# Startup order on the Scalar and Vector engines, and pass order with later waits inside the query projection

A Trainium2 kernel in raw Bass, reviewed for correctness before it was run.

## The reference

~~~python
import numpy as np
import jax
import jax.numpy as jnp
def _softmax(x, axis=-1):
    return jax.nn.softmax(x, axis=axis)
def _gelu(x):
    return jax.nn.gelu(x, approximate=True)
def _silu(x):
    return jax.nn.silu(x)
def _sigmoid(x):
    return jax.nn.sigmoid(x)
def _layernorm(x, axis=-1, eps=1e-05):
    m = jnp.mean(x, axis=axis, keepdims=True)
    v = jnp.var(x, axis=axis, keepdims=True)
    return (x - m) / jnp.sqrt(v + eps)
def _scatter_add(tgt, idx, src, axis=0):
    return tgt.at[idx].add(src)
def _segment_sum(src, seg, n):
    return jax.ops.segment_sum(src, seg, n)
kernel_name = 'mk_xattn_seq_d1_seqx_r4_e76003'
def setup_inputs(seed: int=0):
    np.random.seed(seed)
    _w = jnp.asarray
    def _rec_inputs():
        import jax
        import jax.numpy as jnp
        _rk = jax.random.key(seed)
        x = -0.0002928 + 1 * jax.random.normal(jax.random.fold_in(_rk, 1), (4, 1024, 256), jnp.float32)
        _lenS = 1024 - jax.random.randint(jax.random.fold_in(_rk, 7), (4,), 0, max(1, 1024 // 4) + 1, jnp.int32)
        _lenS2 = 64 - jax.random.randint(jax.random.fold_in(_rk, 8), (4,), 0, max(1, 64 // 4) + 1, jnp.int32)
        _ctx_1024P = jax.random.normal(jax.random.fold_in(_rk, 11), (4, 16, 256), jnp.float32)
        _ctx_1024c = jax.random.dirichlet(jax.random.fold_in(_rk, 511), 0.3 * jnp.ones((16,), jnp.float32), (4, 64))
        _ctx_1024t = jnp.einsum('bsk,bkd->bsd', _ctx_1024c, _ctx_1024P)
        _ctx_1024t = _ctx_1024t * jax.lax.rsqrt(jnp.mean(jnp.square(_ctx_1024t)) + 1e-12) * 0.953939
        ctx_1024 = -1.39393e-06 + 0.999914 * (_ctx_1024t + 0.3 * jax.random.normal(jax.random.fold_in(_rk, 611), (4, 64, 256), jnp.float32))
        _validS = jnp.arange(1024)[None, :] < _lenS[:, None]
        _validS2 = jnp.arange(64)[None, :] < _lenS2[:, None]
        _causal = jnp.tril(jnp.ones((1024, 1024), dtype=bool))
        mask_BxSxS2_ik1 = jnp.where(jnp.broadcast_to(_validS2[:, None, :], (4, 1024, 64)), 1, 0).astype(jnp.int32)
        return (x, ctx_1024, mask_BxSxS2_ik1)
    x, ctx_1024, mask_BxSxS2_ik1 = _rec_inputs()
    def _L0_xattn_setup():
        import jax, jax.numpy as jnp
        import numpy as np
        D_MODEL = 256
        NUM_HEADS = 16
        D_K = D_MODEL // NUM_HEADS
        LN_EPS = 1e-05
        def _split_heads(x):
            B, S, _ = x.shape
            return x.reshape(B, S, NUM_HEADS, D_K).transpose(0, 2, 1, 3)
        key = jax.random.key(seed)
        ks = jax.random.split(key, 16)
        B, SQ, SK = (2, 512, 512)
        s = 1.0 / np.sqrt(D_MODEL)
        inp = {'query': jax.random.normal(ks[0], (B, SQ, D_MODEL), jnp.float32), 'key': jax.random.normal(ks[1], (B, SK, D_MODEL), jnp.float32), 'value': jax.random.normal(ks[2], (B, SK, D_MODEL), jnp.float32), 'mask': jax.random.randint(ks[3], (B, SQ, SK), 0, 2, jnp.int32), 'w_q': jax.random.normal(ks[4], (D_MODEL, D_MODEL), jnp.float32) * s, 'b_q': jnp.zeros((D_MODEL,), jnp.float32), 'w_k': jax.random.normal(ks[5], (D_MODEL, D_MODEL), jnp.float32) * s, 'b_k': jnp.zeros((D_MODEL,), jnp.float32), 'w_v': jax.random.normal(ks[6], (D_MODEL, D_MODEL), jnp.float32) * s, 'b_v': jnp.zeros((D_MODEL,), jnp.float32), 'w_o': jax.random.normal(ks[7], (D_MODEL, D_MODEL), jnp.float32) * s, 'b_o': jnp.zeros((D_MODEL,), jnp.float32), 'ln_gamma': jnp.ones((D_MODEL,), jnp.float32), 'ln_beta': jnp.zeros((D_MODEL,), jnp.float32)}
        return inp
    _L0_xattn_all = _L0_xattn_setup()
    _L0_xattn_in = {k: v for k, v in _L0_xattn_all.items() if k in ('w_q', 'b_q', 'w_k', 'b_k', 'w_v', 'b_v', 'w_o', 'b_o', 'ln_gamma', 'ln_beta')}
    del _L0_xattn_all
    return {'x': x, 'ctx_1024': ctx_1024, 'mask_BxSxS2_ik1': mask_BxSxS2_ik1, 'L0_xattn_w_q': _L0_xattn_in['w_q'], 'L0_xattn_b_q': _L0_xattn_in['b_q'], 'L0_xattn_w_k': _L0_xattn_in['w_k'], 'L0_xattn_b_k': _L0_xattn_in['b_k'], 'L0_xattn_w_v': _L0_xattn_in['w_v'], 'L0_xattn_b_v': _L0_xattn_in['b_v'], 'L0_xattn_w_o': _L0_xattn_in['w_o'], 'L0_xattn_b_o': _L0_xattn_in['b_o'], 'L0_xattn_ln_gamma': _L0_xattn_in['ln_gamma'], 'L0_xattn_ln_beta': _L0_xattn_in['ln_beta']}
def reference(x, ctx_1024, mask_BxSxS2_ik1, L0_xattn_w_q, L0_xattn_b_q, L0_xattn_w_k, L0_xattn_b_k, L0_xattn_w_v, L0_xattn_b_v, L0_xattn_w_o, L0_xattn_b_o, L0_xattn_ln_gamma, L0_xattn_ln_beta):
    import jax
    import jax.numpy as jnp
    def _L0_xattn_ref(query, key, value, mask, w_q, b_q, w_k, b_k, w_v, b_v, w_o, b_o, ln_gamma, ln_beta):
        import jax, jax.numpy as jnp
        import numpy as np
        D_MODEL = 256
        NUM_HEADS = 16
        D_K = D_MODEL // NUM_HEADS
        LN_EPS = 1e-05
        def _split_heads(x):
            B, S, _ = x.shape
            return x.reshape(B, S, NUM_HEADS, D_K).transpose(0, 2, 1, 3)
        residual = query
        Q = _split_heads(jnp.einsum('bsd,ed->bse', query, w_q) + b_q)
        K = _split_heads(jnp.einsum('bsd,ed->bse', key, w_k) + b_k)
        V = _split_heads(jnp.einsum('bsd,ed->bse', value, w_v) + b_v)
        scores = jnp.einsum('bhqd,bhkd->bhqk', Q, K) / jnp.sqrt(jnp.float32(D_K))
        scores = jnp.where(mask[:, None, :, :] == 0, jnp.float32(-1000000000.0), scores)
        attn = jax.nn.softmax(scores, axis=-1)
        ctx = jnp.einsum('bhqk,bhkd->bhqd', attn, V)
        B, H, SQ, Dk = ctx.shape
        ctx = ctx.transpose(0, 2, 1, 3).reshape(B, SQ, D_MODEL)
        out = jnp.einsum('bsd,ed->bse', ctx, w_o) + b_o + residual
        mu = jnp.mean(out, axis=-1, keepdims=True)
        var = jnp.mean(jnp.square(out - mu), axis=-1, keepdims=True)
        out = (out - mu) * jax.lax.rsqrt(var + LN_EPS) * ln_gamma + ln_beta
        return out
    x = _L0_xattn_ref(x, ctx_1024, ctx_1024, mask_BxSxS2_ik1, L0_xattn_w_q, L0_xattn_b_q, L0_xattn_w_k, L0_xattn_b_k, L0_xattn_w_v, L0_xattn_b_v, L0_xattn_w_o, L0_xattn_b_o, L0_xattn_ln_gamma, L0_xattn_ln_beta)
    return x
_drawn_inputs = setup_inputs
def setup_inputs(seed=0):
    import zlib
    import numpy as np
    out = dict(_drawn_inputs(seed))
    spreads = {'L0_xattn_b_q': (0.0, 0.381),
     'L0_xattn_b_k': (0.0, 0.8),
     'L0_xattn_b_v': (0.0, 0.1),
     'L0_xattn_b_o': (0.0, 0.1),
     'L0_xattn_ln_gamma': (1.0, 0.2),
     'L0_xattn_ln_beta': (0.0, 0.1)}
    factors = {}
    for name, (base, spread) in spreads.items():
        noise = np.random.default_rng([zlib.crc32(name.encode()), seed]).standard_normal(out[name].shape)
        drawn = base * np.exp(spread * noise) if base else spread * noise
        out[name] = jnp.asarray(drawn.astype(out[name].dtype))
    for name, factor in factors.items():
        out[name] = (out[name] * factor).astype(out[name].dtype)
    return out
~~~

## The kernel before

This version passed the check below.

~~~python
from contextlib import ExitStack
import numpy as np
import concourse.bass as bass
from concourse import mybir
F32 = mybir.dt.float32
F32R = mybir.dt.float32r
I32 = mybir.dt.int32
ALU = mybir.AluOpType
ACT = mybir.ActivationFunctionType
AX_X = mybir.AxisListType.X
P = 128
BATCHES, QUERIES, KEYS, D = 4, 1024, 64, 256
HEADS = 16
DK = D // HEADS
CHUNK = 512
TILES = CHUNK // P
PER_BATCH = QUERIES // CHUNK
CHUNKS = BATCHES * PER_BATCH
PAIRS = HEADS // 2
PC = D // P
QB = 8
QN = CHUNK // QB
SCALE = float(DK) ** -0.5
BIG = 2.0 ** 100
EPS = 1e-5
NQ = 3
NP_ = 3
MAX_SLOTS = {0: (0, 2), 2: (0, 3), 5: (1, 0), 7: (1, 1)}
FIRST_MAX_SLOTS = {0: (0, 0), 1: (0, 1), 2: (0, 2), 3: (0, 3), 5: (1, 0), 7: (1, 1)}
Q_SLOTS = (0, 3)
FIRST_Q_SLOTS = (1, 3)
IDENT, ID64, HEAD, BLOCK, ONES = 0, P, P + KEYS, P + KEYS + 8, P + KEYS + 12
CONSTS = ONES + 2 * 32
def build(nc, xT, x, maskT, ctxT, wq, wk, wv, wo, bias_cols, bias_rows, consts, out):
    with ExitStack() as ctx:
        def sb(name, shape, dt=F32):
            return ctx.enter_context(nc.sbuf_tensor(name, shape, dt))
        def bank(name, n=1):
            return ctx.enter_context(nc.psum_tensor(name, [P, n, 512], F32))
        def sem(name):
            return ctx.enter_context(nc.semaphore(name))
        con = sb("con", [P, CONSTS])
        bcol = sb("bcol", [P, 4])
        brow = sb("brow", [P, 4, D])
        ctx_t = sb("ctx_t", [P, PC, BATCHES, 2, KEYS])
        wq_sb = sb("wq_sb", [P, PC, D])
        wk_sb = sb("wk_sb", [P, PC, D])
        wv_sb = sb("wv_sb", [P, PC, D])
        wo_sb = sb("wo_sb", [P, PC, D])
        wq_h = sb("wq_h", [P, PC, D], F32R)
        wq_l = sb("wq_l", [P, PC, D], F32R)
        kt = sb("kt", [P, 2, BATCHES, KEYS])
        k_h = sb("k_h", [P, 2, BATCHES, KEYS], F32R)
        k_l = sb("k_l", [P, 2, BATCHES, KEYS], F32R)
        keys_mask = sb("keys_mask", [P, 2, 2, 2, 256], F32R)
        keys_low = sb("keys_low", [P, 2, 2, 2, 256], F32R)
        keys_max = sb("keys_max", [P, 2, 2, 2, 256], F32R)
        v_bd = sb("v_bd", [P, BATCHES, PAIRS, 32])
        xt_sb = sb("xt_sb", [P, 2, PC, CHUNK])
        xt_h = sb("xt_h", [P, 2, PC, CHUNK], F32R)
        xt_l = sb("xt_l", [P, 2, PC, CHUNK], F32R)
        m_sb = sb("m_sb", [KEYS, 2, CHUNK], I32)
        q_high = sb("q_high", [P, NQ, 2, 2, CHUNK], F32R)
        q_low = sb("q_low", [P, NQ, 2, 2, CHUNK], F32R)
        nmax = sb("nmax", [P, 2, TILES, HEADS])
        probs = sb("probs", [P, NP_, CHUNK])
        cx = sb("cx", [P, 2, 2, CHUNK])
        den_sb = sb("den_sb", [P, 2, CHUNK])
        den_t = sb("den_t", [P, 2, QN])
        rec_t = sb("rec_t", [P, 2, QN])
        rec = sb("rec", [P, 2, 2, CHUNK])
        cn = sb("cn", [P, 2, 2, CHUNK])
        x_sb = sb("x_sb", [P, 3, TILES, D])
        xb = sb("xb", [P, 3, TILES, D])
        res = sb("res", [P, 2, TILES, D])
        stat = sb("stat", [P, 2, TILES, 6])
        mv = sb("mv", [P, 2, TILES, 2])
        veps = sb("veps", [P, 2, TILES])
        rstd = sb("rstd", [P, 2, TILES])
        nmean = sb("nmean", [P, 2, TILES])
        shift = sb("shift", [P, 2, TILES])
        half_neg = sb("half_neg", [P, TILES])
        y = sb("y", [P, 2, TILES, D])
        rec_dram = nc.dram_tensor("rec_dram", (2, P, QN), F32, kind="Internal").ap()
        ps_max = bank("ps_max", 2)
        ps_s = bank("ps_s", 2)
        ps_c = bank("ps_c")
        ps_d = bank("ps_d")
        ps_q = bank("ps_q")
        ps_o = bank("ps_o")
        in_con, in_ctx, in_wk, in_wq, in_wv, in_wo, in_rows = (sem(n) for n in (
            "in_con", "in_ctx", "in_wk", "in_wq", "in_wv", "in_wo", "in_rows"))
        in_xt = [sem(f"in_xt{i}") for i in range(2)]
        in_mask = [sem(f"in_mask{i}") for i in range(2)]
        in_x = [sem(f"in_x{i}") for i in range(3)]
        k_done, v_done = sem("k_done"), sem("v_done")
        q_done, max_done, turn_done = sem("q_done"), sem("max_done"), sem("turn_done")
        s_done, pv_done, o_done = sem("s_done"), sem("pv_done"), sem("o_done")
        wqh_done, kh_done, kfix_done, kmax_done = sem("wqh_done"), sem("kh_done"), sem("kfix_done"), sem("kmax_done")
        xh_done, h_done, e_done, neg_done = sem("xh_done"), sem("h_done"), sem("e_done"), sem("neg_done")
        cx_done, den_done, y_done = sem("cx_done"), sem("den_done"), sem("y_done")
        wql_done, kt_done, kblk_done, vbd_done = (sem(n) for n in (
            "wql_done", "kt_done", "kblk_done", "vbd_done"))
        xl_done, mask_done, l_done, nm_done = sem("xl_done"), sem("mask_done"), sem("l_done"), sem("nm_done")
        rec_done, cn_done, res_done, bn_done, mv_done = (sem(n) for n in (
            "rec_done", "cn_done", "res_done", "bn_done", "mv_done"))
        fill_done, kl_done, klow_done, xb_done, ln_done, gam_done, bet_done = (sem(n) for n in (
            "fill_done", "kl_done", "klow_done", "xb_done", "ln_done", "gam_done", "bet_done"))
        den_in = [sem(f"den_in{i}") for i in range(2)]
        rec_out = [sem(f"rec_out{i}") for i in range(2)]
        rec_in = [sem(f"rec_in{i}") for i in range(2)]
        stored = [sem(f"stored{i}") for i in range(2)]
        def region(p):
            return p // 4, (p // 2) % 2, p % 2
        def rows(half):
            return slice(64 * half, 64 * half + 64)
        def query_bank(n):
            return {1: ps_d, 3: ps_c}.get(n, ps_q)
        def max_bank(c, t):
            return ps_s if c == 0 and t % 2 else ps_max
        def next_batch(step):
            b = step // PER_BATCH + 1
            return b if step % PER_BATCH == PER_BATCH - 1 and b < BATCHES else None
        def max_tiles(step, slot):
            ahead = (FIRST_MAX_SLOTS if step == 1 else MAX_SLOTS).get(slot)
            return (step + ahead[0], ahead[1]) if ahead and step + ahead[0] < CHUNKS else None
        REC_DMAS, DEN_DMAS = 2, 4
        block = ctx.enter_context(nc.Block())
        @block.sync
        def _(sp):
            def load_xt(c):
                if c >= 2:
                    sp.wait_ge(xl_done, c - 1)
                    sp.wait_ge(xh_done, c - 1)
                sp.dma_start(xt_sb[:, c % 2], xT[c]).then_inc(in_xt[c % 2], 16)
            def load_mask(c):
                if c >= 2:
                    sp.wait_ge(mask_done, 2 * (c - 1))
                sp.dma_start(m_sb[:, c % 2], maskT[c]).then_inc(in_mask[c % 2], 16)
            def load_x(c):
                if c >= 3:
                    sp.wait_ge(xb_done, c - 2)
                sp.dma_start(x_sb[:, c % 3], x[c]).then_inc(in_x[c % 3], 16)
            def spread_denominators(c):
                sp.wait_ge(den_done, c + 1)
                if c >= 2:
                    sp.wait_ge(rec_done, c - 1)
                for quad in range(4):
                    sp.dma_start(den_t[32 * quad:32 * quad + 32, c % 2],
                                 den_sb[32 * quad:32 * quad + 4, c % 2].rearrange("r (b n) -> r b n", b=QB)
                                 ).then_inc(den_in[c % 2], 16)
            def broadcast_reciprocals(c):
                sp.wait_ge(rec_done, c + 1)
                if c >= 2:
                    sp.wait_ge(cn_done, 2 * (c - 1))
                sp.dma_start(rec_dram[c % 2], rec_t[:, c % 2]).then_inc(rec_out[c % 2], 16)
                sp.wait_ge(rec_out[c % 2], 16 * (c // 2 + 1))
                for j in range(2):
                    sp.dma_start(rec[:, c % 2, j],
                                 rec_dram[c % 2].rearrange("(g j b) n -> g j (b n)", j=2, b=QB)[:, j]
                                 .unsqueeze(1).to_broadcast([8, DK, CHUNK])).then_inc(rec_in[c % 2], 16)
            def store(c):
                sp.wait_ge(bet_done, c + 1)
                sp.dma_start(out[c], y[:, c % 2]).then_inc(stored[c % 2], 16)
            sp.dma_start(wq_sb[:], wq).then_inc(in_wq, 16)
            load_xt(0)
            sp.dma_start(ctx_t[:], ctxT).then_inc(in_ctx, 16)
            sp.dma_start(wk_sb[:], wk).then_inc(in_wk, 16)
            sp.dma_start(con[:], consts).then_inc(in_con, 16)
            sp.dma_start(bcol[:], bias_cols).then_inc(in_con, 16)
            load_mask(0)
            load_xt(1)
            sp.dma_start(wv_sb[:], wv).then_inc(in_wv, 16)
            sp.dma_start(brow[:], bias_rows.to_broadcast([P, 4, D])).then_inc(in_rows, 16)
            load_mask(1)
            load_xt(2)
            load_mask(2)
            load_x(0)
            sp.dma_start(wo_sb[:], wo).then_inc(in_wo, 16)
            load_x(1)
            for step in range(1, CHUNKS + 3):
                if step + 2 < CHUNKS:
                    load_xt(step + 2)
                    load_mask(step + 2)
                if step + 1 < CHUNKS:
                    load_x(step + 1)
                if 0 <= step - 2 < CHUNKS:
                    spread_denominators(step - 2)
                if 0 <= step - 2 < CHUNKS:
                    broadcast_reciprocals(step - 2)
                if 0 <= step - 4 < CHUNKS:
                    store(step - 4)
            store(CHUNKS - 1)
            for c in (CHUNKS - 2, CHUNKS - 1):
                sp.wait_ge(stored[c % 2], 16 * (c // 2 + 1))
        @block.tensor
        def _(pe):
            def project_keys():
                pe.wait_ge(in_ctx, 16)
                pe.wait_ge(in_wk, 16)
                for j in range(2):
                    for d in range(PC):
                        mm = pe.matmul(ps_max[:, j, 0:256], wk_sb[:, d, j * P:(j + 1) * P],
                                       ctx_t[:, d, :, 0, :], start=d == 0, stop=d == PC - 1)
                mm.then_inc(k_done, 1)
            def project_values():
                pe.wait_ge(in_wv, 16)
                for b in range(BATCHES):
                    for d in range(PC):
                        mm = pe.matmul(ps_max[:, b // 2, (b % 2) * 256:(b % 2) * 256 + 256],
                                       ctx_t[:, d, b], wv_sb[:, d], start=d == 0, stop=d == PC - 1)
                mm.then_inc(v_done, 1)
            def project_queries(c, j):
                pe.wait_ge(xh_done, c + 1)
                pe.wait_ge(xl_done, c + 1)
                n = 2 * c + j
                if n == 0:
                    pe.wait_ge(wqh_done, 1)
                    pe.wait_ge(wql_done, 1)
                elif n not in (1, 3):
                    pe.wait_ge(l_done, {2: 2, 4: 6}.get(n, 2 * n))
                for d in range(PC):
                    for w, a in ((wq_h, xt_h), (wq_l, xt_h), (wq_h, xt_l)):
                        mm = pe.matmul(query_bank(n)[:, 0], w[:, d, j * P:(j + 1) * P], a[:, c % 2, d],
                                       start=d == 0 and w is wq_h and a is xt_h,
                                       stop=d == PC - 1 and a is xt_l)
                mm.then_inc(q_done, 1)
            def max_scores(c, t):
                n = TILES * c + t
                b = c // PER_BATCH
                s = b % 2
                if t == 0:
                    pe.wait_ge(h_done, 4 * (c + 1))
                    pe.wait_ge(mask_done, 2 * (c + 1))
                    pe.wait_ge(kblk_done, 2 * (b + 1))
                    pe.wait_ge(kfix_done, 2 if b == 0 else 8)
                    if c == 0:
                        pe.wait_ge(kt_done, 2)
                    if c == 1:
                        pe.wait_ge(vbd_done, 2 * BATCHES)
                if c:
                    pe.wait_ge(nm_done, n)
                elif t >= 2:
                    pe.wait_ge(nm_done, n - 1)
                for half in range(2):
                    for j in range(2):
                        g = 2 * half + j
                        mm = pe.matmul(max_bank(c, t)[:, g // 2, (g % 2) * 256:(g % 2) * 256 + 256],
                                       q_high[:, c % NQ, half, j, t * P:(t + 1) * P],
                                       keys_mask[:, s, half, j], start=True, stop=True)
                mm.then_inc(max_done, 1)
            def turn_max(c):
                pe.wait_ge(nm_done, TILES * (c + 1))
                if c >= 3:
                    pe.wait_ge(res_done, 2 * (c - 2))
                if c == 0:
                    pe.wait_ge(in_con, 32)
                for t in range(TILES):
                    mm = pe.transpose(ps_o[0:HEADS, 0, t * P:(t + 1) * P], nmax[:, c % 2, t],
                                      con[:, IDENT:IDENT + P])
                mm.then_inc(turn_done, 1)
            def scores(c, p):
                k = PAIRS * c + p
                j, half, pp = region(p)
                s = (c // PER_BATCH) % 2
                if k >= 2:
                    pe.wait_ge(e_done, k - 1)
                if p == 0:
                    pe.wait_ge(kmax_done, 2 * (c // PER_BATCH + 1))
                    pe.wait_ge(klow_done, 2 * (c // PER_BATCH + 1))
                    if c == 0:
                        pe.wait_ge(kfix_done, 4)
                    pe.wait_ge(l_done, 4 * (c + 1))
                lo, hi = pp * P, pp * P + P
                pe.matmul(ps_s[:, k % 2], keys_mask[:, s, half, j, lo:hi], q_high[:, c % NQ, half, j],
                          start=True, stop=False)
                pe.matmul(ps_s[:, k % 2], keys_low[:, s, half, j, lo:hi], q_high[:, c % NQ, half, j],
                          start=False, stop=False)
                if p == 0:
                    pe.wait_ge(neg_done, 2 * (c + 1))
                pe.matmul(ps_s[:, k % 2], keys_max[:, s, half, j, lo:hi], q_low[:, c % NQ, half, j],
                          start=False, stop=True).then_inc(s_done, 1)
            def values(k):
                c, p = divmod(k, PAIRS)
                b = c // PER_BATCH
                j, quad = p // 4, p % 4
                pe.wait_ge(e_done, k + 1)
                if k == 0:
                    pe.wait_ge(vbd_done, 2 * BATCHES)
                    pe.wait_ge(l_done, 8)
                if quad == 0 and 2 * c + j >= 1:
                    pe.wait_ge(cx_done, 2 * c + j)
                pe.matmul(ps_c[32 * quad:32 * quad + 32, 0], v_bd[:, b, p], probs[:, k % NP_],
                          start=True, stop=True)
                if p == 0 and c >= 1:
                    pe.wait_ge(den_done, c)
                pe.matmul(ps_d[32 * quad:32 * quad + 32, 0], con[:, ONES + 32 * j:ONES + 32 * j + 32],
                          probs[:, k % NP_], start=j == 0, stop=j == 1,
                          skip_group_check=True).then_inc(pv_done, 1)
            def output(c, i):
                if c == 0 and i == 0:
                    pe.wait_ge(in_wo, 16)
                pe.wait_ge(cn_done, 2 * (c + 1))
                if i == 0:
                    pe.wait_ge(res_done, 2 * c) if c else None
                    pe.wait_ge(neg_done, 2 * min(c + 3, CHUNKS))
                else:
                    pe.wait_ge(res_done, 2 * c + 1)
                for t in range(2):
                    for j in range(PC):
                        mm = pe.matmul(ps_o[:, 0, t * 256:t * 256 + 256],
                                       cn[:, c % 2, j, (2 * i + t) * P:(2 * i + t + 1) * P], wo_sb[:, j],
                                       start=j == 0, stop=j == PC - 1)
                mm.then_inc(o_done, 1)
            project_queries(0, 0)
            project_keys()
            project_queries(0, 1)
            max_scores(0, 0)
            max_scores(0, 1)
            project_queries(1, 0)
            max_scores(0, 2)
            max_scores(0, 3)
            project_queries(1, 1)
            turn_max(0)
            project_values()
            for step in range(1, CHUNKS + 3):
                front, back, last = step, step - 1, step - 2
                q_slots = FIRST_Q_SLOTS if step == 1 else Q_SLOTS
                for slot in range(PAIRS):
                    k = PAIRS * back + slot
                    if 0 <= back < CHUNKS:
                        scores(back, slot)
                    if 0 <= k - 1 < PAIRS * CHUNKS:
                        values(k - 1)
                    if slot in q_slots and front + 1 < CHUNKS:
                        project_queries(front + 1, q_slots.index(slot))
                    if max_tiles(step, slot):
                        max_scores(*max_tiles(step, slot))
                    if slot == 4 and front < CHUNKS:
                        turn_max(front)
                    if slot == 7 and 0 <= last < CHUNKS:
                        output(last, 0)
                    if slot == 1 and 0 <= step - 3 < CHUNKS:
                        output(step - 3, 1)
        @block.scalar
        def _(act):
            def high_x(c):
                act.wait_ge(in_xt[c % 2], 16 * (c // 2 + 1))
                if c >= 2:
                    act.wait_ge(q_done, 2 * (c - 1))
                act.activation(xt_h[:, c % 2], xt_sb[:, c % 2], ACT.Copy).then_inc(xh_done, 1)
            def high_queries(c, j):
                act.wait_ge(q_done, 2 * c + j + 1)
                if c >= NQ:
                    act.wait_ge(s_done, PAIRS * (c - NQ + 1))
                for half in range(2):
                    act.activation(q_high[rows(half), c % NQ, half, j], query_bank(2 * c + j)[rows(half), 0], ACT.Identity,
                                   bias=bcol[rows(half), j:j + 1]).then_inc(h_done, 1)
            def fixed_mask_rows(s):
                act.wait_ge(in_con, 32)
                for half in range(2):
                    other = rows(1 - half)
                    act.activation(keys_mask[other, s, half].rearrange("p j (h k) -> p (j h) k", k=KEYS),
                                   con[other, ID64:ID64 + KEYS].unsqueeze(1).to_broadcast([64, 8, KEYS]),
                                   ACT.Copy).then_inc(kfix_done, 1)
            def fixed_max_rows(s):
                for half in range(2):
                    other = rows(1 - half)
                    act.activation(keys_max[other, s, half].rearrange("p j (h k) -> p (j h) k", k=KEYS),
                                   con[other, ID64 + 8 * half:ID64 + 8 * half + 8].unsqueeze(2).to_broadcast([64, 8, KEYS]),
                                   ACT.Copy).then_inc(kfix_done, 1)
            def max_block(b, half):
                act.wait_ge(kblk_done, 2 * b + half + 1)
                if b >= 2:
                    act.wait_ge(s_done, PAIRS * PER_BATCH * (b - 1))
                act.activation(keys_max[rows(half), b % 2, half], keys_mask[rows(half), b % 2, half].bitcast(F32),
                               ACT.Copy).then_inc(kmax_done, 1)
            def exponentials(k):
                act.wait_ge(s_done, k + 1)
                if k >= NP_:
                    act.wait_ge(pv_done, k - NP_ + 1)
                act.activation(probs[:, k % NP_], ps_s[:, k % 2], ACT.Exp).then_inc(e_done, 1)
            def negative_max(c):
                act.wait_ge(turn_done, c + 1)
                if c in (0, 2):
                    act.wait_ge(fill_done, 2 if c == 0 else 4)
                if c >= NQ:
                    act.wait_ge(s_done, PAIRS * (c - NQ + 1))
                for half in range(2):
                    o = 64 * (1 - half)
                    act.activation(q_low[o:o + HEADS, c % NQ, half],
                                   ps_o[0:HEADS, 0].unsqueeze(1).to_broadcast([HEADS, 2, CHUNK]),
                                   ACT.Copy).then_inc(neg_done, 1)
            def context_out(c, j):
                act.wait_ge(pv_done, PAIRS * c + 4 * j + 4)
                if c >= 2:
                    act.wait_ge(cn_done, 2 * (c - 1))
                act.activation(cx[:, c % 2, j], ps_c[:, 0], ACT.Copy).then_inc(cx_done, 1)
            def denominators_out(c):
                act.wait_ge(pv_done, PAIRS * (c + 1))
                if c >= 2:
                    act.wait_ge(den_in[c % 2], 16 * DEN_DMAS * (c // 2))
                act.activation(den_sb[:, c % 2], ps_d[:, 0], ACT.Copy).then_inc(den_done, 1)
            def normalised(c, t):
                act.wait_ge(ln_done, 4 * (c + 1))
                if c >= 2:
                    act.wait_ge(stored[c % 2], 16 * (c // 2))
                act.activation(y[:, c % 2, t], res[:, c % 2, t], ACT.Identity, bias=shift[:, c % 2, t:t + 1],
                               scale=rstd[:, c % 2, t:t + 1]).then_inc(y_done, 1)
            act.wait_ge(in_wq, 16)
            act.activation(wq_h[:], wq_sb[:], ACT.Copy).then_inc(wqh_done, 1)
            high_x(0)
            high_x(1)
            high_queries(0, 0)
            fixed_mask_rows(0)
            act.wait_ge(kt_done, 2)
            act.activation(k_h[:], kt[:], ACT.Copy).then_inc(kh_done, 1)
            fixed_max_rows(0)
            high_queries(0, 1)
            max_block(0, 0)
            max_block(0, 1)
            high_queries(1, 0)
            high_queries(1, 1)
            negative_max(0)
            high_x(2)
            for step in range(1, CHUNKS + 3):
                front, back, last, norm = step, step - 1, step - 2, step - 3
                q_slots = FIRST_Q_SLOTS if step == 1 else Q_SLOTS
                for slot in range(PAIRS):
                    if 0 <= back < CHUNKS:
                        exponentials(PAIRS * back + slot)
                    if slot == 0 and 0 <= last < CHUNKS:
                        context_out(last, 1)
                        denominators_out(last)
                    if slot == 4 and 0 <= back < CHUNKS:
                        context_out(back, 0)
                    if step == 1 and slot == 0:
                        fixed_mask_rows(1)
                        fixed_max_rows(1)
                    if slot - 1 in q_slots and front + 1 < CHUNKS:
                        high_queries(front + 1, q_slots.index(slot - 1))
                    if slot == 2 and front + 2 < CHUNKS:
                        high_x(front + 2)
                    if slot in (3, 6) and next_batch(step):
                        max_block(next_batch(step), slot // 6)
                    if slot == 5 and front < CHUNKS:
                        negative_max(front)
                    if slot >= 4 and 0 <= norm < CHUNKS:
                        normalised(norm, slot - 4)
        @block.vector
        def _(dve):
            def low_x(c):
                dve.wait_ge(xh_done, c + 1)
                if c >= 2:
                    dve.wait_ge(q_done, 2 * (c - 1))
                dve.tensor_tensor(xt_l[:, c % 2], xt_sb[:, c % 2], xt_h[:, c % 2].bitcast(F32),
                                  ALU.subtract).then_inc(xl_done, 1)
            def mask_rows(c):
                dve.wait_ge(in_mask[c % 2], 16 * (c // 2 + 1))
                if c >= NQ:
                    dve.wait_ge(s_done, PAIRS * (c - NQ + 1))
                for half in range(2):
                    dve.tensor_scalar(q_high[rows(1 - half), c % NQ, half],
                                      m_sb[:, c % 2].unsqueeze(1).to_broadcast([KEYS, 2, CHUNK]),
                                      0.0, -BIG, ALU.is_equal, ALU.mult).then_inc(mask_done, 1)
            def low_queries(c, j):
                if c >= NQ:
                    dve.wait_ge(s_done, PAIRS * (c - NQ + 1))
                for half in range(2):
                    dve.wait_ge(h_done, 4 * c + 2 * j + half + 1)
                    dve.scalar_tensor_tensor(q_low[rows(half), c % NQ, half, j], query_bank(2 * c + j)[rows(half), 0],
                                             bcol[rows(half), j:j + 1],
                                             q_high[rows(half), c % NQ, half, j].bitcast(F32),
                                             ALU.add, ALU.subtract).then_inc(l_done, 1)
            def maxima(c, t):
                dve.wait_ge(max_done, TILES * c + t + 1)
                if c >= 2:
                    dve.wait_ge(turn_done, c - 1)
                dve.tensor_reduce(nmax[:, c % 2, t], max_bank(c, t)[:].rearrange("p a (h k) -> p (a h) k", k=KEYS),
                                  AX_X, ALU.max, negate=True).then_inc(nm_done, 1)
            def high_blocks(b, half):
                if b >= 2:
                    dve.wait_ge(s_done, PAIRS * PER_BATCH * (b - 1))
                r = rows(half)
                for j in range(2):
                    blk = dve.tensor_tensor(keys_mask[r, b % 2, half, j].rearrange("p (h k) -> p h k", k=KEYS),
                                            k_h[r, j, b].bitcast(F32).unsqueeze(1).to_broadcast([64, 4, KEYS]),
                                            con[r, BLOCK:BLOCK + 4].unsqueeze(2).to_broadcast([64, 4, KEYS]),
                                            ALU.mult)
                blk.then_inc(kblk_done, 1)
            def reciprocals(c):
                dve.wait_ge(den_in[c % 2], 16 * DEN_DMAS * (c // 2 + 1))
                if c >= 2:
                    dve.wait_ge(rec_in[c % 2], 16 * REC_DMAS * (c // 2))
                dve.reciprocal(rec_t[:, c % 2], den_t[:, c % 2]).then_inc(rec_done, 1)
            def divide(c):
                dve.wait_ge(rec_in[c % 2], 16 * REC_DMAS * (c // 2 + 1))
                dve.wait_ge(cx_done, 2 * (c + 1))
                if c >= 2:
                    dve.wait_ge(o_done, 2 * (c - 1))
                for j in range(2):
                    dve.tensor_tensor(cn[:, c % 2, j], cx[:, c % 2, j], rec[:, c % 2, j],
                                      ALU.mult).then_inc(cn_done, 1)
            def residual(c, i):
                dve.wait_ge(o_done, 2 * c + i + 1)
                dve.wait_ge(xb_done, c + 1)
                if c >= 2:
                    dve.wait_ge(y_done, TILES * (c - 1))
                two = slice(2 * i, 2 * i + 2)
                dve.tensor_tensor(res[:, c % 2, two], ps_o[:, 0].rearrange("p (t d) -> p t d", t=2),
                                  xb[:, c % 3, two], ALU.add).then_inc(res_done, 1)
            def moments(c, i):
                n = 2 * c + i + 1
                dve.wait_ge(res_done, n)
                if c >= 2:
                    dve.wait_ge(ln_done, 4 * (c - 1))
                for t in (2 * i, 2 * i + 1):
                    dve.bn_stats(stat[:, c % 2, t], res[:, c % 2, t]).then_inc(bn_done, 1)
                dve.wait_ge(bn_done, 2 * n)
                for t in (2 * i, 2 * i + 1):
                    dve.bn_aggr(mv[:, c % 2, t], stat[:, c % 2, t]).then_inc(mv_done, 1)
            dve.wait_ge(wqh_done, 1)
            dve.tensor_tensor(wq_l[:], wq_sb[:], wq_h[:].bitcast(F32), ALU.subtract).then_inc(wql_done, 1)
            low_x(0)
            low_x(1)
            mask_rows(0)
            dve.wait_ge(in_con, 32)
            dve.wait_ge(fill_done, 2)
            low_queries(0, 0)
            dve.wait_ge(k_done, 1)
            for j in range(2):
                dve.tensor_scalar(kt[:, j], ps_max[:, j, 0:256].rearrange("p (b k) -> p b k", k=KEYS),
                                  bcol[:, 2 + j:3 + j], SCALE, ALU.add, ALU.mult).then_inc(kt_done, 1)
            dve.wait_ge(kh_done, 1)
            high_blocks(0, 0)
            high_blocks(0, 1)
            low_queries(0, 1)
            for t in range(TILES):
                maxima(0, t)
            dve.wait_ge(v_done, 1)
            dve.wait_ge(fill_done, 3)
            dve.wait_ge(in_rows, 16)
            for b in range(BATCHES):
                for h in range(2):
                    r = rows(h)
                    dve.tensor_tensor(
                        v_bd[r, b, :, 16 * h:16 * h + 16],
                        ps_max[r, b // 2, (b % 2) * 256:(b % 2) * 256 + 256].rearrange(
                            "k (p e) -> k p e", e=32)[:, :, 16 * h:16 * h + 16],
                        brow[r, 0].rearrange("k (p e) -> k p e", e=32)[:, :, 16 * h:16 * h + 16],
                        ALU.add).then_inc(vbd_done, 1)
            mask_rows(1)
            low_queries(1, 0)
            low_queries(1, 1)
            low_x(2)
            dve.wait_ge(fill_done, 4)
            for step in range(1, CHUNKS + 3):
                front, last, norm = step, step - 2, step - 3
                q_slots = FIRST_Q_SLOTS if step == 1 else Q_SLOTS
                for slot in range(PAIRS):
                    if slot == 0 and 0 <= norm < CHUNKS:
                        residual(norm, 0)
                        moments(norm, 0)
                    if slot == 2 and 0 <= norm < CHUNKS:
                        residual(norm, 1)
                        moments(norm, 1)
                    if slot - 1 == q_slots[0] and front + 1 < CHUNKS:
                        low_queries(front + 1, 0)
                    if slot < 5 and max_tiles(step, slot):
                        maxima(*max_tiles(step, slot))
                    if slot in (2, 3) and next_batch(step):
                        high_blocks(next_batch(step), slot - 2)
                    if slot == 3 and front + 1 < CHUNKS:
                        mask_rows(front + 1)
                    if slot == 3 and 0 <= last < CHUNKS:
                        reciprocals(last)
                    if slot == 4 and front + 1 < CHUNKS:
                        low_queries(front + 1, 1)
                    if slot == 5 and front + 2 < CHUNKS:
                        low_x(front + 2)
                    if slot == 5 and max_tiles(step, slot):
                        maxima(*max_tiles(step, slot))
                    if slot == 6 and 0 <= last < CHUNKS:
                        divide(last)
                    if slot == 7 and max_tiles(step, slot):
                        maxima(*max_tiles(step, slot))
        @block.gpsimd
        def _(pool):
            def with_bias(c):
                pool.wait_ge(in_x[c % 3], 16 * (c // 3 + 1))
                if c >= 3:
                    pool.wait_ge(res_done, 2 * (c - 2))
                pool.tensor_tensor(xb[:, c % 3], x_sb[:, c % 3],
                                   brow[:, 1].unsqueeze(1).to_broadcast([P, TILES, D]), ALU.add).then_inc(xb_done, 1)
            def low_blocks(b):
                if b >= 2:
                    pool.wait_ge(s_done, PAIRS * PER_BATCH * (b - 1))
                for j in range(2):
                    pool.tensor_tensor(
                        keys_low[:, b % 2, :, j].rearrange("p f (h k) -> p f h k", k=KEYS),
                        k_l[:, j, b].bitcast(F32).unsqueeze(1).unsqueeze(1).to_broadcast([P, 2, 4, KEYS]),
                        con[:, HEAD:HEAD + 8].rearrange("p (f h) -> p f h", f=2).unsqueeze(3)
                        .to_broadcast([P, 2, 4, KEYS]), ALU.mult).then_inc(klow_done, 1)
            def deviations(c):
                i = c % 2
                pool.wait_ge(mv_done, TILES * (c + 1))
                if c >= 2:
                    pool.wait_ge(y_done, TILES * (c - 1))
                pool.tensor_scalar(veps[:, i], mv[:, i, :, 1], EPS, 1.0, ALU.add, ALU.mult).then_inc(ln_done, 1)
                pool.tensor_scalar(nmean[:, i], mv[:, i, :, 0], -1.0, 0.0, ALU.mult, ALU.add).then_inc(ln_done, 1)
                pool.wait_ge(ln_done, 4 * c + 2)
                pool.tensor_tensor(rstd[:, i], veps[:, i], half_neg[:], ALU.pow).then_inc(ln_done, 1)
                pool.wait_ge(ln_done, 4 * c + 3)
                pool.tensor_tensor(shift[:, i], nmean[:, i], rstd[:, i], ALU.mult).then_inc(ln_done, 1)
            def affine(c):
                i = c % 2
                pool.wait_ge(y_done, TILES * (c + 1))
                pool.tensor_tensor(y[:, i], y[:, i], brow[:, 2].unsqueeze(1).to_broadcast([P, TILES, D]),
                                   ALU.mult).then_inc(gam_done, 1)
                pool.wait_ge(gam_done, c + 1)
                pool.tensor_tensor(y[:, i], y[:, i], brow[:, 3].unsqueeze(1).to_broadcast([P, TILES, D]),
                                   ALU.add).then_inc(bet_done, 1)
            pool.memset(half_neg[:], -0.5).then_inc(fill_done, 1)
            pool.memset(q_low[:, 0:2].bitcast(F32), 0.0).then_inc(fill_done, 1)
            pool.memset(v_bd[:], 0.0).then_inc(fill_done, 1)
            pool.memset(q_low[:, 2:NQ].bitcast(F32), 0.0).then_inc(fill_done, 1)
            pool.wait_ge(fill_done, 4)
            pool.wait_ge(kt_done, 2)
            pool.wait_ge(kh_done, 1)
            pool.tensor_tensor(k_l[:], kt[:], k_h[:].bitcast(F32), ALU.subtract).then_inc(kl_done, 1)
            pool.wait_ge(kl_done, 1)
            pool.wait_ge(in_con, 32)
            low_blocks(0)
            pool.wait_ge(in_rows, 16)
            for step in range(1, CHUNKS + 3):
                if 0 <= step - 1 < CHUNKS:
                    with_bias(step - 1)
                if 0 <= step - 3 < CHUNKS:
                    deviations(step - 3)
                if next_batch(step):
                    low_blocks(next_batch(step))
                if 0 <= step - 3 < CHUNKS:
                    affine(step - 3)
def kernel(x, ctx_1024, mask_BxSxS2_ik1, L0_xattn_w_q, L0_xattn_b_q, L0_xattn_w_k, L0_xattn_b_k, L0_xattn_w_v,
           L0_xattn_b_v, L0_xattn_w_o, L0_xattn_b_o, L0_xattn_ln_gamma, L0_xattn_ln_beta):
    import concourse.bacc as bacc
    from concourse.bass_utils import run_bass_kernel_spmd
    x, ctx, mask = (np.asarray(a) for a in (x, ctx_1024, mask_BxSxS2_ik1))
    def weight(w):
        return np.ascontiguousarray(np.asarray(w).T.reshape(PC, P, D).transpose(1, 0, 2))
    chunks = x.reshape(CHUNKS, CHUNK, D)
    consts = np.zeros((P, CONSTS), np.float32)
    row = np.arange(P)
    consts[row, IDENT + row] = 1
    consts[row, ID64 + row % 64] = 1
    consts[row, HEAD + row // DK] = 1
    consts[row, BLOCK + row % 64 // DK] = 1
    for j in range(2):
        consts[row, ONES + 32 * j + 2 * (row // 64) + j] = 1
    arrays = {
        "xT": np.ascontiguousarray(chunks.transpose(0, 2, 1).reshape(CHUNKS, PC, P, CHUNK).transpose(0, 2, 1, 3)),
        "x": np.ascontiguousarray(chunks.reshape(CHUNKS, TILES, P, D).transpose(0, 2, 1, 3)),
        "maskT": np.ascontiguousarray(mask.reshape(CHUNKS, CHUNK, KEYS).transpose(0, 2, 1)),
        "ctxT": np.ascontiguousarray(np.broadcast_to(
            ctx.transpose(2, 0, 1).reshape(PC, P, BATCHES, 1, KEYS), (PC, P, BATCHES, 2, KEYS)
        ).transpose(1, 0, 2, 3, 4)),
        "wq": weight(L0_xattn_w_q), "wk": weight(L0_xattn_w_k),
        "wv": weight(L0_xattn_w_v), "wo": weight(L0_xattn_w_o),
        "bias_cols": np.ascontiguousarray(np.concatenate(
            [np.asarray(b).reshape(PC, P).T for b in (L0_xattn_b_q, L0_xattn_b_k)], axis=1)),
        "bias_rows": np.stack([np.asarray(b) for b in (
            L0_xattn_b_v, L0_xattn_b_o, L0_xattn_ln_gamma, L0_xattn_ln_beta)])[None],
        "consts": consts,
    }
    nc = bacc.Bacc("TRN2", target_bir_lowering=False, num_devices=1)
    args = [nc.dram_tensor(n, a.shape, mybir.dt.from_np(a.dtype), kind="ExternalInput").ap()
            for n, a in arrays.items()]
    out = nc.dram_tensor("out", (CHUNKS, P, TILES, D), F32, kind="ExternalOutput").ap()
    build(nc, *args, out)
    r = run_bass_kernel_spmd(nc, [arrays], core_ids=[0])
    return r.results[0]["out"].transpose(0, 2, 1, 3).reshape(BATCHES, QUERIES, D)
~~~

## The change

The change shortens the path to the first scores. The query projection now runs both contraction halves of each high/low pass together, so the high-by-high matmuls can start before the low parts of the weights and of x exist; the waits for `wql_done` and `xl_done` move to the passes that need them. In the prologue the key projection is evacuated and rounded ahead of the mask rows, the first low queries and the constant key rows. The second chunk's low queries are taken ahead of the block-diagonal value fill.

~~~diff
--- before.py
+++ after.py
@@ -211,17 +211,19 @@
                                        ctx_t[:, d, b], wv_sb[:, d], start=d == 0, stop=d == PC - 1)
                 mm.then_inc(v_done, 1)
             def project_queries(c, j):
                 pe.wait_ge(xh_done, c + 1)
-                pe.wait_ge(xl_done, c + 1)
                 n = 2 * c + j
                 if n == 0:
                     pe.wait_ge(wqh_done, 1)
-                    pe.wait_ge(wql_done, 1)
                 elif n not in (1, 3):
                     pe.wait_ge(l_done, {2: 2, 4: 6}.get(n, 2 * n))
-                for d in range(PC):
-                    for w, a in ((wq_h, xt_h), (wq_l, xt_h), (wq_h, xt_l)):
+                for w, a in ((wq_h, xt_h), (wq_l, xt_h), (wq_h, xt_l)):
+                    if w is wq_l and n == 0:
+                        pe.wait_ge(wql_done, 1)
+                    if a is xt_l:
+                        pe.wait_ge(xl_done, c + 1)
+                    for d in range(PC):
                         mm = pe.matmul(query_bank(n)[:, 0], w[:, d, j * P:(j + 1) * P], a[:, c % 2, d],
                                        start=d == 0 and w is wq_h and a is xt_h,
                                        stop=d == PC - 1 and a is xt_l)
                 mm.then_inc(q_done, 1)
@@ -411,11 +413,11 @@
             act.activation(wq_h[:], wq_sb[:], ACT.Copy).then_inc(wqh_done, 1)
             high_x(0)
             high_x(1)
             high_queries(0, 0)
-            fixed_mask_rows(0)
             act.wait_ge(kt_done, 2)
             act.activation(k_h[:], kt[:], ACT.Copy).then_inc(kh_done, 1)
+            fixed_mask_rows(0)
             fixed_max_rows(0)
             high_queries(0, 1)
             max_block(0, 0)
             max_block(0, 1)
@@ -522,22 +524,24 @@
             dve.wait_ge(wqh_done, 1)
             dve.tensor_tensor(wq_l[:], wq_sb[:], wq_h[:].bitcast(F32), ALU.subtract).then_inc(wql_done, 1)
             low_x(0)
             low_x(1)
-            mask_rows(0)
             dve.wait_ge(in_con, 32)
-            dve.wait_ge(fill_done, 2)
-            low_queries(0, 0)
             dve.wait_ge(k_done, 1)
             for j in range(2):
                 dve.tensor_scalar(kt[:, j], ps_max[:, j, 0:256].rearrange("p (b k) -> p b k", k=KEYS),
                                   bcol[:, 2 + j:3 + j], SCALE, ALU.add, ALU.mult).then_inc(kt_done, 1)
+            mask_rows(0)
+            dve.wait_ge(fill_done, 2)
+            low_queries(0, 0)
             dve.wait_ge(kh_done, 1)
             high_blocks(0, 0)
             high_blocks(0, 1)
             low_queries(0, 1)
             for t in range(TILES):
                 maxima(0, t)
+            low_queries(1, 0)
+            low_queries(1, 1)
             dve.wait_ge(v_done, 1)
             dve.wait_ge(fill_done, 3)
             dve.wait_ge(in_rows, 16)
             for b in range(BATCHES):
@@ -549,10 +553,8 @@
                             "k (p e) -> k p e", e=32)[:, :, 16 * h:16 * h + 16],
                         brow[r, 0].rearrange("k (p e) -> k p e", e=32)[:, :, 16 * h:16 * h + 16],
                         ALU.add).then_inc(vbd_done, 1)
             mask_rows(1)
-            low_queries(1, 0)
-            low_queries(1, 1)
             low_x(2)
             dve.wait_ge(fill_done, 4)
             for step in range(1, CHUNKS + 3):
                 front, last, norm = step, step - 2, step - 3
~~~

## The check

The check is the build for the chip, then a run in the instruction-level simulator with its race detector on. The run must end, and the outputs must be finite and agree with the reference within bounds. The ways it can end:

A. it passes
B. a data race: two accesses to the same memory (SBUF, PSUM or DRAM) that nothing orders, a PSUM bank conflict among them
C. a semaphore race: a wait that different increments can meet, or an increment or clear that is not ordered with a wait and can change what the wait sees
D. deadlock or hang: instructions wait on each other for ever, whether the build finds the cycle, the simulator stops, or the run times out
E. NaN or inf turns up in an output or on the way
F. wrong values: finite, but they differ from the reference by more than the check allows
G. a read of memory that was never written or still holds another tile's data, or an access out of bounds
H. the build refuses the kernel: no space, an operand or instruction that the hardware rules do not allow, or a check of the builder such as low-precision accumulation
I. the chip stops the program with an error

## The review, before the run

**Query projection.** The loop order is now pass, then `d`. `start` is true only for the first matmul (`d == 0 and w is wq_h and a is xt_h`). `stop` is true only for the last. All six products are still issued.

- `xt_h` and `wq_h` are covered at the top by `xh_done` and, at n == 0, `wqh_done`.
- `wq_l` is first read after `wait_ge(wql_done, 1)`; later calls follow it in PE order.
- `xt_l` is first read after `wait_ge(xl_done, c + 1)`.
- A wait inside an open group is harmless, because PE issues nothing else to that bank meanwhile. `scores` already does this with `neg_done`.

The early `xl_done` wait could have guarded something else. `high_x(c)` overwrites `xt_h`, which `low_x(c-2)` reads, behind `q_done >= 2*(c-1)`. PE still passes `xl_done` before it raises `q_done`, so that chain holds. The bank itself is guarded by `l_done`: 2 for n=2, 6 for n=4, 2n afterwards. n=1 and n=3 are the first uses of `ps_d` and `ps_c`.

**Prologue deadlock trace.**
- DVE runs `wq_l`, `low_x(0)`, `low_x(1)`, then waits `in_con` and `k_done`. PE reaches `project_keys` after `project_queries(0, 0)`, which needs only wql=1 and xl=1, both already raised.
- `kt_done` reaches 2, and ACT makes `k_h` after `high_queries(0, 0)`. DVE meanwhile runs `mask_rows(0)` and `low_queries(0, 0)`, which need h_done 1 and 2, raised before ACT waits on `kt_done`.
- `high_blocks` need `kh_done`. `low_queries(0, 1)` needs h_done 4, so q_done 2, which PE gives without DVE's help.
- `max_scores(0, 0)` needs h 4, mask 2, kblk 2, kfix 2 and kt 2; all arrive.
- `low_queries(1, 1)` now precedes `wait_ge(v_done, 1)`. It needs h_done 8, so q_done 4. `project_queries(1, 1)` sits before `project_values` on PE and depends on no later DVE work than earlier maxima (nm_done 2). There is no cycle.
- SP's `load_mask(2)` waits mask_done 2, now later. Everything `mask_rows(0)` needs (wq, xt 0, ctx, wk, con, bcol, mask 0, xt 1) is issued before it.

**Counts.** `l_done` still runs 2, 4, 6, 8 in the order (0,0), (0,1), (1,0), (1,1). `mask_done`, `kfix_done` and `h_done` also keep their order, each from one engine. No threshold changes meaning.

**Transitive orders that might have been lost.**
- `l_done >= 8` used to imply `vbd_done` and `mask_rows(1)`. Consumers wait directly: `max_scores(1, 0)` on `vbd_done` 8 and `mask_done` 4, `values(0)` on `vbd_done` 8 and `l_done` 8.
- `kt_done` used to imply `mask_rows(0)`. `max_scores(0, 0)` and `load_mask(2)` wait on `mask_done` themselves.
- ACT's `in_con` wait now follows `k_h`, which reads only `kt`; `fixed_mask_rows` still waits before reading `con`.
- DVE waits `fill_done` 2 before its first `q_low` write, and `in_con` 32 before `bcol`.

**PSUM.** `ps_max` passes from keys to maxima by `kt_done`, to values by nm_done 4 in `turn_max(0)`, and to chunk 1 by `vbd_done`. `ps_q` is reused at n=2 after l_done 2. `ps_c` is read by `low_queries(1, 1)` before `values` writes it, by l_done 8. When ACT and DVE share a query bank they are on different 64-row halves, or ordered by `h_done`.

**Numerics.** Only the summation order of six products changes.

**Least trusted place.** `high_queries(0, 0)` reads `bcol` on ACT without waiting `in_con`. It is preceded by `high_x(1)`, whose `in_xt[1]` load is queued on SP after `bcol`. The Trainium skill's DMA page says completion is not FIFO per issuing engine, so this rests on both loads using the same SDMA engines, as their 128 partitions give. It is identical in the earlier version, which passed, and ACT's order up to that point is unchanged.

Chances: A 93%, B 3%, C 1%, D 1%, E 0.5%, F 0.5%, G 0.5%, H 0.4%, I 0.1%.

Forecast: A

## The result

The version passed the check.

## Which parts matter

Each of these was run through the same check:

- the change without its part at lines 215 to 215 (from `pe.wait_ge(xl_done, c + 1)`) of the kernel before: passed the check
- the change without its part at lines 219 to 223 (from `pe.wait_ge(wql_done, 1)`) of the kernel before: failed with a data race ("RaceCondition: Single-core race (core 0) / READ(xt_l) without proper synchronization with prior op WRITE(xt_l) which is DVE instruction #2, but this READ is only synchronized with DVE instructions through #1. / Prior Instruction I-1701 : DVE TensorTensor wait:S[xh_done]>=1 out=[dt.float32r@xt_l_set:[[2048, 128], [1, 1024]]] in=[dt.float32@xt_sb_set:[[2048, 128], [1, 1024]], dt.float32@xt_h_set:[[2048, 128], [1, 1024]]] op=AluOpType.subtract  update:S[xl_done]++1")
- the change without its part at lines 526 to 529 (from `mask_rows(0)`) of the kernel before: failed with a data race ("RaceCondition: Single-core race (core 0) / WRITE(q_high) without proper synchronization with prior op WRITE(q_high) which is DVE instruction #4, but this WRITE is only synchronized with DVE instructions through #2. / Prior Instruction I-1721 : DVE TensorScalarPtr wait:S[in_mask0]>=16 out=[dt.float32r@q_high_set+393216:[[6144, 64], [1, 1024]]] in=[dt.int32@m_sb_set:[[1024, 64], [0, 2], [1, 512]], 0, -1267650600228229400000000000000] op0=AluOpType.is_equal reverse0=False op1=AluOpType.mult reverse1=False apply_transpose=False is_tensor_scalar_addr=False is")

## Why

**The late `xl_done` wait decides the query projection.** Vector writes `xt_l` in `low_x(c)` and raises `xl_done`. PE now reads it only in the third pass, after `if a is xt_l:` / `pe.wait_ge(xl_done, c + 1)`.

The run that put the old text back at lines 219 to 223 shows what the wait is worth. That mixture has lost the early wait at line 215 and never gains the late one. It raced on `xt_l`: the writer is DVE instruction #2, and the read is ordered only through #1. Counted out, #1 is the `wq_l` subtraction and #2 is `low_x(0)`, which matches the printed `S[xh_done]>=1`. The old order kept `wql_done`, and that accounts for "through #1".

The run that kept the early wait at line 215 as well passed. The early wait is therefore redundant, not harmful, and moving it is a matter of time and not of correctness.

**Other users of the early wait.** `high_x(c)` overwrites the `xt_h` slot that `low_x(c - 2)` reads, behind `q_done >= 2 * (c - 1)`. The matmul that raises `q_done` comes after the `xl_done` wait in PE's program, so the chain survives the move.

**The accumulation group.** `start` is true only for the first of the six matmuls and `stop` only for the last. PE writes nothing else between them, so the waits inside the open group cost only time.

**The moved Vector work.** `mask_rows(0)` and `low_queries(0, 0)` now follow the two writes of `kt`. Their readers wait on their own counters:
- `max_scores(0, 0)` waits `mask_done` 2, `kblk_done` 2 and `kt_done` 2.
- `project_queries(1, 0)` reuses `ps_q` after `l_done` 2.
- `scores(0, 0)` waits `l_done` 4.

The order of `l_done` is unchanged: (0,0), (0,1), (1,0), (1,1).

The run without lines 526 to 529 is a mixture too. By the message, the old `mask_rows(0)` is back, its first write being DVE instruction #4, after the `wq_l` subtraction and two `low_x` calls; the old `low_queries(0, 0)` at line 529 is back with it. The inserted copy further down belongs to another part of the diff and evidently stayed, so the mask rows are written twice, and no wait between the two covers the first writes. The second writer is not printed. It is inferred, because ACT's `high_queries` writes the other partitions and later users of the slot wait on `s_done`. "Through #2" fits the `k_done` and `h_done` waits, which reach back through PE to `xl_done` 1. This run shows that the two halves of the move belong together. It does not show that the old place was wrong; the earlier version had it there and passed.

**Second-chunk low queries before the value fill.** `low_queries(1, 1)` needs `h_done` 8, hence `q_done` 4. PE issues `project_queries(1, 1)` before `turn_max(0)` and `project_values()`, so it does not depend on the `v_done` wait that follows in Vector's code. `values(0)` writes `ps_d` and `ps_c` only after `l_done` 8, when both early query banks have been read. `vbd_done` is waited for by name in `max_scores(1, 0)` and `values(0)`, so `l_done` 8 no longer having to imply it does no harm.

**Not settled.** ACT's later `fixed_mask_rows(0)` and the earlier `low_queries(1, ...)` were not tested apart (not run). No timing is shown, so a gain is not established.

## On a chip

`high_queries(0, 0)` reads `bcol` on ACT before ACT's first `in_con` wait, ordered only by `in_xt[1]`, whose load is queued later on SP; the earlier version does the same. The Trainium skill's page "DMA: Bandwidth & Descriptors" says completion is not FIFO per issuing engine where a later DMA runs on fewer SDMA engines than the earlier one; here both loads have 128 partitions, and the simulator accepted the read. Nothing shown measures the kernel on a chip.

## The review in hindsight

The forecast was right. The step that decided it is "`xt_l` is first read after `wait_ge(xl_done, c + 1)`", together with the check that PE still passes this wait before it raises `q_done`. The run that lost the wait raced on exactly that tensor.

The list of transitive orders also mattered. It asked what `l_done >= 8` and `kt_done` had implied before the move and found a direct wait for each reader it named.

One gap: the review closes `ps_c` by `l_done` 8 but names `ps_d` only as a first use at n=1 and does not close its reuse: `low_queries(0, 1)` reads it and `values(0)` also writes it. The same wait covers it, so the verdict does not change.

## What to carry to other kernels

When a wait moves from the top of a helper to a later pass, find the first access it guards and check that the wait still precedes it; one run here lost the wait and raced at once. Then list what the old wait or order implied for every engine, and find a direct wait, or a chain through another engine's waits, for each. When work is moved, check that it is gone from the old place: the run with only half the move raced on `q_high`, most likely because the rows were written twice on one engine without a wait that covers the first write.
